# A change to a kernel

A Trainium2 kernel in raw Bass. Each change is traced through the code before it is run; then its result is given, and at the end why.

## The inputs

From the reference program:

~~~python
kernel_name = 'mk_xattn_ffn_d4_seqx_r8_2a48ef'
~~~

The reference program's inputs, by name, type and shape:

~~~text
x: float32 [4, 512, 128]
ctx_1024: float32 [4, 77, 128]
mask_Bx1xSxS2_bk1: bool [4, 1, 512, 77]
mask_BxS2_ik0: int32 [4, 77]
mask_1x1xSxS2_bk0: bool [1, 1, 512, 77]
L0_xattn_Wq: float32 [128, 128]
L0_xattn_bq: float32 [128]
L0_xattn_Wk: float32 [128, 128]
L0_xattn_bk: float32 [128]
L0_xattn_Wv: float32 [128, 128]
L0_xattn_bv: float32 [128]
L0_xattn_Wo: float32 [128, 128]
L0_xattn_bo: float32 [128]
L0_ffn_ln_gamma: float32 [128]
L0_ffn_ln_beta: float32 [128]
L0_ffn_gate_w: float32 [8, 128]
L0_ffn_w1: float32 [8, 256, 128]
L0_ffn_w2: float32 [8, 128, 256]
L1_xattn_q_w: float32 [128, 128]
L1_xattn_q_b: float32 [128]
L1_xattn_k_w: float32 [128, 128]
L1_xattn_k_b: float32 [128]
L1_xattn_v_w: float32 [128, 128]
L1_xattn_v_b: float32 [128]
L1_ffn_Wg: float32 [8, 128, 512]
L1_ffn_Wu: float32 [8, 128, 512]
L1_ffn_Wd: float32 [8, 512, 128]
L2_xattn_Wq: float32 [128, 128]
L2_xattn_Wk: float32 [128, 128]
L2_xattn_Wv: float32 [128, 128]
L2_xattn_Wo: float32 [128, 128]
L2_ffn_w1_shared: float32 [128, 512]
L2_ffn_w2_shared: float32 [512, 128]
L2_ffn_w1_routed: float32 [8, 128, 512]
L2_ffn_w2_routed: float32 [8, 512, 128]
L2_ffn_w_router: float32 [128, 8]
L3_xattn_gamma_media: float32 [128]
L3_xattn_beta_media: float32 [128]
L3_xattn_gamma_lat: float32 [128]
L3_xattn_beta_lat: float32 [128]
L3_xattn_Wq: float32 [128, 1024]
L3_xattn_bq: float32 [1024]
L3_xattn_Wkv: float32 [128, 2048]
L3_xattn_bkv: float32 [2048]
L3_xattn_Wo: float32 [1024, 128]
L3_xattn_bo: float32 [128]
L3_ffn_gate_w: float32 [128, 8]
L3_ffn_w1: float32 [8, 128, 512]
L3_ffn_w3: float32 [8, 128, 512]
L3_ffn_w2: float32 [8, 512, 128]
~~~

## The kernel

This version passes the check below. Parts that the changes do not touch are left out, as marked.

~~~python
import concourse.bass as bass
from concourse import mybir
from contextlib import ExitStack
PHASES = 8
B, S, D = 4, 512, 128
KC = 77
P = 128
NT = B * S // P
TB = 4
NB = NT // TB
EPS = 1e-5
NE = 8
# ... lines 13 to 15 left out
GW = HG * KC
# ... lines 17 to 21 left out
LH, LD = 8, 128
KEYS = S + KC
KP = KC + 1
XS = 4
# ... lines 26 to 28 left out
def build(nc, x_in, ctx_t, ctx_rows, mask0, mask1, mask2, attn_w, cols, rows, gates,
# ... lines 30 to 35 left out
    ds = bass.ds
    stack = ExitStack()
    with stack:
        def sb(name, shape, dt=f32):
            return stack.enter_context(nc.sbuf_tensor(name, shape, dt))
        def sem(name):
            return stack.enter_context(nc.semaphore(name))
        psum = stack.enter_context(nc.psum_tensor("psum", [P, 8 * 512], f32))
        def bank(n, width=512):
            return psum[:, n * 512:n * 512 + width]
        x = sb("x", [P, NT, D])
        xh = sb("xh", [P, NT * P], f32r)
        xl = sb("xl", [P, NT * P], f32r)
        xn = sb("xn", [P, NT, D])
# ... lines 50 to 52 left out
        stats = sb("stats", [P, NT, 6])
        mv = sb("mv", [P, NT, 2])
        vpe = sb("vpe", [P, NT])
        nhv = sb("nhv", [P, NT])
        seed = sb("seed", [P, NT], i32)
        rstd = sb("rstd", [P, NT])
        rtmp = sb("rtmp", [P, NT])
        rstd2 = sb("rstd2", [P, NT])
# ... lines 61 to 65 left out
        prows = sb("prows", [P, 3, D])
        worow = sb("worow", [1, D])
# ... lines 68 to 95 left out
        wraw = sb("wraw", [P, 3072])
        kf = wraw[:, 2560:2560 + B * KC]
        wh = sb("wh", [P, 3072], f32r)
# ... lines 99 to 113 left out
        logits = sb("logits", [P, NT, NE])
        lmax = sb("lmax", [P, NT])
        lsub = sb("lsub", [P, NT, NE])
        lexp = sb("lexp", [P, NT, NE])
        tri = sb("tri", [P, NE, NE])
        above = xn[:, 0:TB * 2, :].rearrange("p t d -> p (t d)").rearrange("p (t a b) -> p t a b", a=NE, b=NE)
        tied = xn[:, TB * 2:, :].rearrange("p t d -> p (t d)").rearrange("p (t a b) -> p t a b", a=NE, b=NE)
        rank = sb("rank", [P, NT, NE])
        xc = sb("xc", [P, 3 * LH + 5])
        xcur = sb("xcur", [P, 3, 2])
        crow = wraw[0:KC, 2048:2048 + B * D].rearrange("k (b d) -> k b d", b=B)
# ... lines 125 to 129 left out
        kxh = [wh[:, 1024 + s * 640:1024 + s * 640 + S + KP] for s in range(2)]
        kxl = [wh[:, 1024 + 2 * 640:1024 + 2 * 640 + S + KP], sb("kxl1", [P, S + KP], f32r)[:]]
# ... lines 132 to 137 left out
        xg = [shared[:, XS * 768 + s * 512:XS * 768 + (s + 1) * 512] for s in range(2)]
        oxh, oxl = [k[:, :, :].rearrange("p l k -> p (l k)")[:, 0:S] for k in (kh, kl)]
        wsum = sb("wsum", [P, NT])
        comb = sb("comb", [P, NT, NE])
        combT = xn[0:NE, :, :].rearrange("e t d -> e (t d)")
        one_rows = sb("one_rows", [NT, P])
        comb_dram = [nc.dram_tensor(f"comb_dram{n}", [NE + 1, NT * P], f32, kind="Internal").ap() for n in range(3)]
# ... lines 145 to 147 left out
        dve_step, act_step, pool_step = sem("dve_step"), sem("act_step"), sem("pool_step")
        xn_ready, xT_ps, xh_done, xl_done = sem("xn_ready"), sem("xT_ps"), sem("xh_done"), sem("xl_done")
        x_done = sem("x_done")
# ... lines 151 to 158 left out
        o_used, ont_ready, ot_done, out_ready, x_upd = (
            sem("o_used"), sem("ont_ready"), sem("ot_done"), sem("out_ready"), sem("x_upd"))
# ... lines 161 to 163 left out
        xg_ready, med_ready, med_ps, med_hi, med_lo, med_f = (
            sem("xg_ready"), sem("med_ready"), sem("med_ps"), sem("med_hi"), sem("med_lo"), sem("med_f"))
        x_split, x_split_hi, x_scaled = sem("x_split"), sem("x_split_hi"), sem("x_scaled")
        xw_in = [sem(f"xw_in{s}") for s in range(2)]
        pj_ps, pj_hi, pj_lo = sem("pj_ps"), sem("pj_hi"), sem("pj_lo")
        xs_ready, xs_max, x_exp, x_rec, x_norm = (
            sem("xs_ready"), sem("xs_max"), sem("x_exp"), sem("x_rec"), sem("x_norm"))
# ... lines 171 to 176 stand in the diff
            def __init__(self, eng, s):
                self.eng, self.sem, self.base, self.n = eng, s, 0, 0
            def link(self, ins):
                self.n += 1
                ins.then_inc(self.sem, 1)
                self.eng.wait_ge(self.sem, self.base + self.n)
# ... lines 183 to 188 left out
        def experts(name, index, route, w_dram, count, unroll, chunks, gated, func):
            f = Experts()
            f.name, f.index, f.route, f.w, f.E, f.U, f.nf, f.gated, f.func = (
                name, index, route, w_dram, count, unroll, chunks, gated, func)
            f.wc = chunks * P * (3 if gated else 2)
            f.iters = count // unroll
            f.NS = unroll * NB
            f.NK = f.NS * chunks
            f.w_in = [sem(f"{name}_w_in{s}") for s in range(unroll)]
            f.cb_in = [sem(f"{name}_cb_in{s}") for s in range(unroll)] if route is not None else None
            f.split = sem(f"{name}_split")
            f.wsplit_hi = sem(f"{name}_wsplit_hi")
# ... lines 201 to 204 left out
            f.hf_done = sem(f"{name}_hf_done")
            f.h_ready = sem(f"{name}_h_ready")
            f.h_used = sem(f"{name}_h_used")
            f.y_used = sem(f"{name}_y_used")
# ... lines 209 to 214 stand in the diff
        phases.append(("attn", 0))
        phases.append(("ffn", experts("f0", 1, 0, f0, NE, 2, 2, False, ACT.Gelu)))
        phases.append(("attn", 1))
        phases.append(("ffn", experts("f1", 3, None, f1, NE, 2, 4, True, ACT.Silu)))
        phases.append(("attn", 2))
        phases.append(("ffn", experts("f2", 5, 1, f2, NE + 1, 3, 4, False, ACT.Silu)))
        phases.append(("wide", None))
        phases.append(("ffn", experts("f3", 7, 2, f3, NE, 2, 4, True, ACT.Silu)))
        phases = phases[:PHASES]
        FF = {1: 0, 3: 1, 5: 2, 6: 3, 7: 4}
# ... lines 225 to 229 left out
        def _(sp):
            sp.dma_start(x[:], x_in.rearrange("b (t p) d -> p (b t) d", p=P)).then_inc(x_loaded, 16)
            sp.dma_start(ctxT[:], ctx_t).then_inc(ctx_loaded, 16)
            sp.dma_start(aw[:], attn_w).then_inc(ctx_loaded, 16)
            sp.dma_start(pcols[:], cols).then_inc(small_loaded, 16)
            sp.dma_start(prows[:, 0:2, :], bcast(rows[0:2, :], P, 0)).then_inc(small_loaded, 16)
            sp.dma_start(worow[:], rows[2:3, :]).then_inc(small_loaded, 16)
            sp.dma_start(xc[:], xcols).then_inc(small_loaded, 16)
            sp.dma_start(crow, ctx_rows.rearrange("b k d -> k b d")).then_inc(small_loaded, 16)
            sp.dma_start(gw[:], gates.rearrange("p (n e) -> p n e", n=3)).then_inc(small_loaded, 16)
            sp.dma_start(m0u, mask0.rearrange("b o (t p) k -> p (b o t) k", p=P)).then_inc(small_loaded, 16)
            sp.dma_start(m1i, bcast(mask1, P, 0)).then_inc(small_loaded, 16)
            sp.dma_start(m2u, mask2.rearrange("b o (t p) k -> p (b o t) k", p=P)).then_inc(small_loaded, 16)
            for kind, f in phases:
                if kind == "wide":
                    sp.wait_ge(x_done, 6)
                    with sp.Fori(0, LH // 2) as i:
                        for s in range(2):
                            sp.wait_ge(x_split, i * 2 + (s + 1))
                            sp.dma_start(wraw[:, s * 512:(s + 1) * 512],
                                         xw[ds(i * 2 + s, 1), :, :].rearrange("e p n -> p (e n)")
                                         ).then_inc(xw_in[s], 16)
                if kind != "ffn":
                    continue
                routed = f.route is not None
                if routed:
                    sp.wait_ge(combT_done, NB * (f.route + 1))
                    sp.dma_start(comb_dram[f.route][0:NE, :], combT[:]).then_inc(comb_stored, 16)
# ... lines 258 to 264 stand in the diff
                        sp.dma_start(wraw[:, s * f.wc:(s + 1) * f.wc],
                                     f.w[ds(i * f.U + s, 1), :, :].rearrange("e p n -> p (e n)")
                                     ).then_inc(f.w_in[s], 16)
                    for s in range(f.U if routed else 0):
                        sp.wait_ge(f.y_used, i * f.NS + (s + 1) * NB)
                        sp.dma_start(combs[s],
                                     comb_dram[f.route][ds(i * f.U + s, 1), :].broadcast_to([P, NT * P])).then_inc(f.cb_in[s], 16)
            sp.wait_ge(x_done, len(phases))
            sp.dma_start(out.rearrange("b (t p) d -> p (b t) d", p=P), x[:]).then_inc(out_stored, 16)
            sp.wait_ge(out_stored, 16)
        @block.gpsimd
        def _(pool):
# ... lines 277 to 308 left out
            for kind, f in phases:
                if kind == "attn":
                    l = f
                    pool.wait_ge(kl_done, l + 1)
                    with pool.Fori(0, 2) as i:
                        for s in range(2):
                            it = i + 2 * l
                            pool.wait_ge(s_ready, it * 32 + (CREDIT + 16 * (s + 1) - 32))
                            for src, dst in ((kh, kbh), (kl, kbl)):
                                ins = g.tensor_tensor(
                                    out=dst[s].rearrange("p (h k) -> p h k", h=H),
                                    in0=bcast(src[:, l, ds(i * 2 * KC + s * KC, KC)].bitcast(f32), H, 1),
                                    in1=bcast(hmask[:], KC, 2), op=ALU.mult)
                            ins.then_inc(kb_ready, 1)
                elif kind == "wide":
                    pool.sem_inc(x_split, 2)
                    pool.wait_ge(x_done, 6)
                    with pool.Fori(0, LH // 2) as i:
                        def split(s):
                            raw, w = wraw[:, s * 512:(s + 1) * 512], slice(s * 512, (s + 1) * 512)
                            pool.wait_ge(xw_in[s], i * 16 + 16)
                            pool.wait_ge(xy_ready, i * 8 + 4 * (s + 1))
                            pool.sem_inc(pool_turn, 1)
                            g.tensor_scalar(raw[:, 0:P], raw[:, 0:P], LD ** -0.5, 1.0, ALU.mult, ALU.mult
# ... lines 333 to 339 stand in the diff
                        split(0)
                        split(1)
                else:
# ... lines 343 to 356 stand in the diff
        @block.scalar
        def _(act):
            a = nc.scalar
            for l in range(3):
# ... lines 361 to 367 left out
            a.activation(mh.rearrange("p (b k) -> p b k", b=B)[:, :, 0:KC],
                         xg[0][:, 0:B * KC].rearrange("p (b k) -> p b k", b=B), ACT.Copy).then_inc(med_hi, 1)
            for n, (kind, f) in enumerate(phases):
                for b in range(NB):
                    if kind == "wide":
                        act.wait_ge(xg_ready, b + 1)
                    else:
                        act.wait_ge(xT_ps, NB * n + b + 1)
                    a.activation(xh[:, b * 512:(b + 1) * 512], xg[b % 2] if kind == "wide" else bank(b), ACT.Copy
                                 ).then_inc(xh_done, 1)
                if kind == "wide":
                    with act.Fori(0, LH // 2) as i:
# ... lines 380 to 416 left out
                        a.activation(xcur[:], xc[:, 0:3 * LH].rearrange("p (c h) -> p c h", h=LH)[:, :, ds(i * 2, 2)],
# ... lines 418 to 433 left out
                if kind == "attn":
                    l, lo = f, (0 if f == 0 else 1)
                    with act.Fori(0, 2) as i:
                        it, io = i + 2 * l, i + 2 * lo
                        def prep(s):
                            act.wait_ge(q_evac, it * 2 + (s + 1))
                            a.activation(qh[s][:], qf, ACT.Copy).then_inc(qh_done, 1)
                        def copy_pT(n):
                            act.wait_ge(pt_ready, it * 32 + (n + 1))
                            if n >= 2:
                                act.wait_ge(pv_done, it * 32 + (n - 1))
# ... lines 445 to 450 left out
                        for t in range(8 + 2):
# ... lines 452 to 458 left out
                            if t < 8:
                                act.wait_ge(s_used, it * 32 + (CREDIT + 4 * t + 4))
                                a.activation(probs[t % 2][:, :, 0:GW], shifted[t % 2][:], ACT.Exp
                                             ).then_inc(p_ready, 1)
                        act.wait_ge(x_upd, it * 8 + 8)
                if kind == "ffn":
                    if f.route is not None:
                        act.wait_ge(lsub_ready, f.route + 1)
                        a.activation(lexp[:], lsub[:], ACT.Exp).then_inc(lexp_ready, 1)
                        for b in range(NB):
                            act.wait_ge(combT_ps, NB * f.route + b + 1)
# ... lines 470 to 495 left out
        def _(dve):
# ... lines 497 to 499 left out
            v.tensor_scalar(maskneg[:, 0], m0u, NEG, None, ALU.mult)
            st.link(v.tensor_scalar(m1f, m1i, 0.0, None, ALU.is_gt))
            v.tensor_reduce(seen[:], m1f, AX.X, ALU.min)
            for b in range(B):
                v.tensor_scalar(maskneg[:, 1, b * TB:(b + 1) * TB], bcast(m1f[:, b], TB, 1), NEG, None, ALU.mult)
            for b in range(B):
                ins = v.tensor_scalar(maskneg[:, 2, b * TB:(b + 1) * TB], m2u, -NEG, NEG, ALU.mult, ALU.add)
            st.link(ins)
            st.link(v.tensor_scalar(seen[:], seen[:], -1.0, 1.0, ALU.mult, ALU.add))
            st.link(v.reciprocal(rden[:, 0:B], seen[:]))
            v.tensor_tensor(seen[:], seen[:], rden[:, 0:B], ALU.mult).then_inc(mask_done, 1)
            dve.wait_ge(ctx_loaded, 32)
            dve.wait_ge(consts, 1)
            for l, c in enumerate((0, 2, None)):
# ... lines 514 to 516 left out
                if c is None:
                    ins = v.tensor_scalar(kf, bank(0, B * KC), HD ** -0.5, None, ALU.mult)
                else:
                    ins = v.tensor_scalar(kf, bank(0, B * KC), pcols[:, c + 1:c + 2], HD ** -0.5,
                                          ALU.add, ALU.mult)
                ins.then_inc(k_free, 1)
                dve.wait_ge(v_ps, l + 1)
                v.tensor_tensor(vall[:, l, :].rearrange("k (b d) -> k b d", b=B),
                                bank(1)[0:KC, :].rearrange("k (b d) -> k b d", b=B),
                                bcast(prows[0:KC, l, :], B, 1), ALU.add).then_inc(v_done, 1)
                dve.wait_ge(kh_done, l + 1)
                v.tensor_tensor(kl[:, l, :], kf, kh[:, l, :].bitcast(f32), ALU.subtract).then_inc(kl_done, 1)
            dve.wait_ge(wq_hi, 1)
            for l, c in enumerate((0, 4, 7)):
                ins = v.tensor_tensor(wql[:, l * P:(l + 1) * P], aw[:, c * P:(c + 1) * P],
                                      wqh[:, l * P:(l + 1) * P].bitcast(f32), ALU.subtract)
            ins.then_inc(wq_lo, 1)
            dve.wait_ge(small_loaded, 16 * 9)
            st.link(v.tensor_scalar(gwg[:], gw[:, 0, :], pcols[:, 4:5], None, ALU.mult))
            v.tensor_copy(gh[:, 0, :], gwg[:])
            st.link(v.tensor_copy(gh[:, 1:3, :], gw[:, 1:3, :]))
            v.tensor_tensor(gl[:, 0, :], gwg[:], gh[:, 0, :].bitcast(f32), ALU.subtract)
            st.link(v.tensor_tensor(gl[:, 1:3, :], gw[:, 1:3, :], gh[:, 1:3, :].bitcast(f32), ALU.subtract))
            st.link(v.memset(betaB[:], 1.0))
            v.tensor_scalar(betaB[:], betaB[:], pcols[:, 5:6], None, ALU.mult).then_inc(gate_ps, 1)
            def rsqrt(dst, var, scale=None, rows=slice(0, P)):
                if scale is not None:
                    st.link(v.tensor_tensor(vpe[rows, :], var, scale, ALU.mult))
                    st.link(v.tensor_tensor(vpe[rows, :], vpe[rows, :], scale, ALU.mult))
                    var = vpe[rows, :]
                st.link(v.tensor_scalar(vpe[rows, :], var, EPS, None, ALU.add))
                v.tensor_scalar(nhv[rows, :], vpe[rows, :], -0.5, None, ALU.mult)
                st.link(v.tensor_scalar(seed[rows, :], vpe[rows, :].bitcast(i32), 1, None, ALU.arith_shift_right))
                st.link(v.tensor_scalar(dst.bitcast(i32), seed[rows, :], -1.0, 1597463007.0, ALU.mult, ALU.add))
                for _ in range(3):
# ... lines 552 to 564 stand in the diff
                ins = v.bn_stats(stats[KB, b, :], crow[:, b, :])
            st.link(ins)
            st.link(v.memset(mv[:], 1.0))
            for b in range(B):
                ins = v.bn_aggr(mv[KB, b, :], stats[KB, b, :])
            st.link(ins)
            rsqrt(rstd[KB, :], mv[KB, :, 1], rows=KB)
            for b in range(B):
                ins = v.tensor_scalar(crow[:, b, :], crow[:, b, :], mv[KB, b, 0:1], rstd[KB, b:b + 1],
                                      ALU.subtract, ALU.mult)
            ins.then_inc(med_ready, 1)
            st.link(v.memset(media[:].bitcast(f32), 0.0))
            st.link(v.tensor_scalar(xc[:, 0:LH], xc[:, 0:LH], LD ** -0.5, None, ALU.mult))
            dve.wait_ge(med_ps, 1)
            v.tensor_scalar(xg[0][:, 0:B * KC], bank(2, B * KC), xc[:, 3 * LH + 1:3 * LH + 2],
                            xc[:, 3 * LH + 2:3 * LH + 3], ALU.mult, ALU.add).then_inc(med_f, 1)
            dve.wait_ge(med_hi, 1)
            mid = [m.rearrange("p (b k) -> p b k", b=B)[:, :, 0:KC] for m in (mh, ml)]
            v.tensor_tensor(mid[1], xg[0][:, 0:B * KC].rearrange("p (b k) -> p b k", b=B), mid[0].bitcast(f32),
                            ALU.subtract).then_inc(med_lo, 1)
# ... lines 585 to 593 stand in the diff
                rsqrt(rstd[:], mv[:, :, 1])
# ... lines 595 to 618 stand in the diff
                        dve.sem_inc(s_used, CREDIT)
                    for s in range(2):
                        st.link(v.memset(probs[s][:, :, GW:GWP], 0.0))
                    per = 8 * (4 + 1) + (8 if l == 1 else 0)
                    with dve.Fori(0, 2) as i:
                        st.enter(i, per)
                        it, io = i + 2 * l, i + 2 * lo
                        def prep(s):
                            dve.wait_ge(q_ps, it * 2 + (s + 1))
                            if s:
                                dve.wait_ge(q_ready, it * 2 + s)
                            if l < 2:
                                ins = v.tensor_scalar(qf, bank(7), pcols[:, 2 * l:2 * l + 1], None, ALU.add)
# ... lines 632 to 634 left out
                            dve.wait_ge(qh_done, it * 2 + (s + 1))
                            v.tensor_tensor(ql[s][:], qf, qh[s][:].bitcast(f32), ALU.subtract).then_inc(q_ready, 1)
                            dve.wait_ge(vx_ps, it * 2 + (s + 1))
                            v.tensor_tensor(
                                vx[s][:, :, :, 0:HD].rearrange("r j h d -> r (j h) d"),
                                bank(7)[0:CH, 0:NCH * D].rearrange("r (n d) -> r n d", d=HD),
                                bcast(cmask[:].rearrange("r j g h -> r (j g h)"), HD, 2),
                                ALU.mult).then_inc(vx_ready, 1)
                        def shift(n):
                            dve.wait_ge(s_ready, it * 32 + (CREDIT + n + 1))
                            s3 = bank(n % 2, GW).rearrange("p (h k) -> p h k", h=HG)
                            st.link(v.tensor_reduce(smax[:, n % 2, :], s3, AX.X, ALU.max))
                            v.tensor_tensor(shifted[(n // 4) % 2][:, n % 4, :].rearrange("p (h k) -> p h k", h=HG),
                                            s3, bcast(smax[:, n % 2, :], KC, 2), ALU.subtract).then_inc(s_used, 1)
                        def norm(t):
                            dve.wait_ge(pv_done, it * 32 + (4 * t + 4))
                            o3 = bank(4 + t % 2, H * VC).rearrange("p (h c) -> p h c", h=H)
                            st.link(v.reciprocal(rden[:], o3[:, :, HD:VC].rearrange("p h c -> p (h c)")))
                            if l == 1:
                                st.link(v.tensor_scalar(rden[:], rden[:], seen[:, ds(2 * i + (t // 4), 1)], None, ALU.mult))
                            if t >= 2 and l != 1:
                                dve.wait_ge(ont_ready, io * 8 + (t - 1))
                            ins = v.tensor_tensor(onorm[t % 2][:], o3[:, :, 0:HD], bcast(rden[:], HD, 2), ALU.mult)
                            ins.then_inc(o_used, 1)
                            if l == 1:
                                dve.wait_ge(o_used, it * 8 + (t + 1))
# ... lines 661 to 672 stand in the diff
                                if t >= 2:
# ... lines 674 to 684 stand in the diff
                    st.link(v.memset(yacc, 0.0))
                    st.link(v.tensor_scalar(yacc, yacc, xc[:, 3 * LH:3 * LH + 1], None, ALU.add))
                    with dve.Fori(0, LH // 2) as i:
                        def part_low(u, part):
                            s, w = u % 2, i * 8 + u
                            dve.wait_ge(pj_hi, w * 4 + (part + 1))
                            add, sub = ALU.add, ALU.subtract
                            if part == 0:
                                ins = v.scalar_tensor_tensor(ql[s][:], bank(0), xc[:, ds(i * 2 + u // NB, 1)],
                                                             qh[s][:].bitcast(f32), add, sub)
                            elif part == 1:
                                ins = v.scalar_tensor_tensor(kxl[s][:, 0:S], bank(0),
                                                             xc[:, ds(i * 2 + (u // NB + LH), 1)],
                                                             kxh[s][:, 0:S].bitcast(f32), add, sub)
                            elif part == 2:
                                v.scalar_tensor_tensor(kxl[s][:, S:S + KP], bank(0, KP),
                                                       xc[:, ds(i * 2 + (u // NB + LH), 1)],
                                                       kxh[s][:, S:S + KP].bitcast(f32), add, sub)
# ... lines 703 to 712 left out
                        def inverse(m):
# ... lines 714 to 719 left out
                            v.tensor_scalar(xdiag[m % XS], ident[:], xrd[:, z], None, ALU.mult).then_inc(x_norm, 1)
                        def turned_low(m):
# ... lines 722 to 725 left out
                            v.tensor_tensor(lo, bank(6).rearrange("p (j q) -> p j q", j=4), hi.bitcast(f32),
                                            ALU.subtract)
                            hi, lo = [xp5[u % 2][p][0:KC, qt * P:(qt + 1) * P] for p in range(2)]
                            v.tensor_tensor(lo, bank(7)[0:KC, 0:P], hi.bitcast(f32), ALU.subtract
                                            ).then_inc(xt_lo, 1)
                        def attended_low(u):
                            dve.wait_ge(xo_hi, i * 8 + (u + 1))
                            v.scalar_tensor_tensor(oxl, bank(1), xc[:, ds(i * 2 + (u // NB + 2 * LH), 1)],
                                                   oxh.bitcast(f32), ALU.add, ALU.subtract).then_inc(xo_lo, 1)
                        def add_out(u):
# ... lines 736 to 739 left out
                            v.tensor_tensor(yb, yb, bank(1), ALU.add).then_inc(xy_used, 1)
                        for part in range(4):
                            part_low(0, part)
                        for u in range(8 + 2):
                            for qt in range(4):
# ... lines 745 to 751 left out
                                if u < 7:
                                    part_low(u + 1, qt)
                                if 1 <= u < 9 and qt == 3:
                                    attended_low(u - 1)
# ... lines 756 to 762 stand in the diff
                            rsqrt(rstd2[:], mv[:, :, 1], rstd[:])
                        dve.wait_ge(lg_ps, f.route + 1)
                        lp = bank(4, NT * NE).rearrange("p (t e) -> p t e", e=NE)
                        if f.route == 0:
                            v.tensor_copy(gbias[:], bank(4)[:, 256:256 + NE])
                            st.link(v.tensor_tensor(logits[:], lp, bcast(rstd2[:], NE, 2), ALU.mult))
                            st.link(v.tensor_tensor(logits[:], logits[:], bcast(gbias[:], NT, 1), ALU.add))
# ... lines 770 to 772 left out
                        v.tensor_tensor(lsub[:], logits[:], bcast(lmax[:], NE, 2), ALU.subtract).then_inc(lsub_ready, 1)
                        mine, other = bcast(logits[:], NE, 3), bcast(logits[:], NE, 2)
                        st.link(v.tensor_tensor(tied[:], other, mine, ALU.is_equal))
                        st.link(v.tensor_tensor(tied[:], tied[:], bcast(tri[:], NT, 1), ALU.mult))
                        st.link(v.tensor_tensor(above[:], other, mine, ALU.is_gt))
                        st.link(v.tensor_tensor(above[:], above[:], tied[:], ALU.add))
                        st.link(v.tensor_reduce(rank[:], above[:], AX.X, ALU.add))
                        st.link(v.tensor_scalar(rank[:], rank[:], 2.0, None, ALU.is_lt))
                        dve.wait_ge(lexp_ready, f.route + 1)
                        st.link(v.tensor_tensor(comb[:], lexp[:], rank[:], ALU.mult))
                        st.link(v.tensor_reduce(wsum[:], (lexp if f.route == 0 else comb)[:], AX.X, ALU.add))
                        st.link(v.reciprocal(wsum[:], wsum[:]))
                        v.tensor_tensor(comb[:], comb[:], bcast(wsum[:], NE, 2), ALU.mult).then_inc(comb_ready, 1)
                    if f.gated:
                        dve.sem_inc(f.hf_done, 2)
                    dve.sem_inc(f.h_ready, 4)
                    dve.sem_inc(f.y_used, f.NS)
                    if f.route is not None:
                        dve.wait_ge(comb_stored, 32 * (f.route + 1))
                    st.link(v.memset(yacc, 0.0))
                    with dve.Fori(0, f.iters) as i:
                        st.enter(i, f.NS if f.route is not None else 0)
                        def low(k):
                            if f.gated:
                                dve.wait_ge(f.g_used, i * f.NK + (k + 3))
                                dve.wait_ge(f.u_ready, i * f.NK + (k + 1))
                                v.tensor_tensor(h_bank(f, k), act_out[k % 2][:], h_bank(f, k), ALU.mult
                                                ).then_inc(f.hf_done, 1)
                        def finish_low(k):
                            dve.wait_ge(f.hh_done, i * f.NK + (k + 1))
                            ins = v.tensor_tensor(hl[k % 4], h_bank(f, k), hh[k % 4].bitcast(f32), ALU.subtract)
                            ins.then_inc(f.h_ready, 1)
                        def result(s):
                            dve.wait_ge(f.h_used, i * f.NK + (f.NK + (s + 1) * f.nf))
                            if s:
# ... lines 808 to 814 stand in the diff
                                st.link(v.tensor_tensor(y, y, combs[e][:, sl], ALU.mult))
                            v.tensor_tensor(yacc[:, sl], yacc[:, sl], y, ALU.add).then_inc(f.y_used, 1)
                        done = 0
                        for k in range(f.NK + 1):
                            if k < f.NK:
# ... lines 820 to 826 stand in the diff
                            result(done)
# ... lines 828 to 834 stand in the diff
            def mm3(dst, lh, ll, rh, rl, start=True, stop=True):
                mm(dst, ll, rh, start=start, stop=False)
                mm(dst, lh, rl, start=False, stop=False)
                return mm(dst, lh, rh, start=False, stop=stop)
            pe.wait_ge(ctx_loaded, 32)
            for l, (ck, cv) in enumerate(((1, 2), (5, 6), (8, 9))):
# ... lines 841 to 845 left out
                for b in range(B):
                    ins = mm(bank(1)[0:KC, b * D:(b + 1) * D], ctxT[:, b * KC:(b + 1) * KC],
# ... lines 848 to 850 left out
            pe.wait_ge(v_done, 3)
            pe.wait_ge(consts, 1)
            pe.wait_ge(med_ready, 1)
            for b in range(B):
# ... lines 855 to 867 stand in the diff
                for b in range(NB):
                    pe.wait_ge(xn_ready, NB * n + b + 1)
                    for t in range(TB):
                        ins = nc.tensor.transpose(bank(b)[:, t * P:(t + 1) * P], xn[:, b * TB + t, :], ident[:])
                    ins.then_inc(xT_ps, 1)
                if kind == "attn":
# ... lines 874 to 878 left out
                    pe.wait_ge(xl_done, NB * (n + 1))
                    with pe.Fori(0, 2) as i:
                        it, io = i + 2 * l, i + 2 * lo
                        def prep(s):
                            if s:
                                pe.wait_ge(vx_ready, it * 2 + s)
                            cur = ds(i * 1024 + s * 512, 512)
                            w = slice(l * P, (l + 1) * P)
                            mm3(bank(7), wqh[:, w], wql[:, w], xh[:, cur], xl[:, cur]).then_inc(q_ps, 1)
                            pe.wait_ge(q_evac, it * 2 + (s + 1))
                            for j in range(NCH):
                                ins = mm(bank(7)[0:CH, j * D:(j + 1) * D], spreadp[:, j * CH:(j + 1) * CH],
                                         vall[:, l, ds(i * 2 * D + s * D, D)], start=True, stop=True)
                            ins.then_inc(vx_ps, 1)
                        def scores(n):
                            t, gr = n // 4, n % 4
                            s, tq = t // 4, t % 4
                            if tq == 0 and gr == 0:
                                pe.wait_ge(q_ready, it * 2 + (s + 1))
                                pe.wait_ge(kb_ready, it * 2 + (s + 1))
                            pe.wait_ge(s_used, it * 32 + (CREDIT + n - 1))
                            q = slice(tq * P, (tq + 1) * P)
                            w = slice(gr * GW, (gr + 1) * GW)
                            dst = bank(n % 2, GW)
                            mm3(dst, qh[s][:, q], ql[s][:, q], kbh[s][:, w], kbl[s][:, w], stop=False)
                            mm(dst.rearrange("p (h k) -> p h k", h=HG), identb[:],
                               maskneg[:, l, ds(i * 8 + t, 1), :].broadcast_to([P, HG, KC]),
                               start=False, stop=True).then_inc(s_ready, 1)
                        def transp(n):
                            t, gr = n // 4, n % 4
                            if gr == 0:
                                pe.wait_ge(p_ready, it * 8 + (t + 1))
                            if n >= 2:
                                pe.wait_ge(pt_done, it * 32 + (n - 1))
# ... lines 913 to 916 left out
                        def values(n):
                            t, gr = n // 4, n % 4
                            if t % 4 == 0 and gr == 0:
                                pe.wait_ge(vx_ready, it * 2 + (t // 4 + 1))
                            if gr == 0 and t >= 2:
                                pe.wait_ge(o_used, it * 8 + (t - 1))
                            pe.wait_ge(pt_done, it * 32 + (n + 1))
# ... lines 924 to 929 left out
                        def turn(t):
                            pe.wait_ge(o_used, it * 8 + (t + 1))
                            if t >= 1:
                                pe.wait_ge(x_upd, it * 8 + t)
# ... lines 934 to 959 left out
                        pe.wait_ge(x_upd, it * 8 + 8)
                elif kind == "wide":
                    pe.wait_ge(xl_done, NB * (n + 1))
                    pe.sem_inc(xy_ready, 8)
                    with pe.Fori(0, LH // 2) as i:
# ... lines 965 to 967 left out
                        def project(u, part):
# ... lines 969 to 983 left out
                            else:
                                for t in range(TB):
                                    tt = slice(b * S + t * P, b * S + (t + 1) * P)
                                    ins = mm3(bank(0)[:, t * P:(t + 1) * P], xh[:, tt], xl[:, tt], *wt(u, 2))
# ... lines 988 to 1028 left out
                        for u in range(8 + 2):
                            for qt in range(4):
# ... lines 1031 to 1036 left out
                                    attend(u - 1, (4, 0))
                                if 1 <= u < 9 and qt == 3:
                                    attend(u - 1, (1, 2, 3))
                                if u < 7:
                                    project(u + 1, qt)
# ... lines 1042 to 1054 stand in the diff
                            ins = mm(bank(4)[:, 256:256 + NE], betaB[:], gw[:, 0, :], start=True, stop=True)
                        ins.then_inc(lg_ps, 1)
                        pe.wait_ge(comb_ready, r + 1)
                        for b in range(NB):
                            for t in range(TB):
                                ins = nc.tensor.transpose(bank(4 + b)[0:NE, t * P:(t + 1) * P],
                                                          comb[:, b * TB + t, :], ident[:])
# ... lines 1062 to 1064 left out
                    with pe.Fori(0, f.iters) as i:
                        def up(k):
                            s, c = k // f.nf, k % f.nf
# ... lines 1068 to 1072 left out
                            if f.gated:
# ... lines 1074 to 1076 left out
                            mm3(bank(k % 2 if f.gated else k % 4), wh[:, w], wl[:, w], xh[:, tk], xl[:, tk]).then_inc(f.g_ready, 1)
                            if f.gated:
                                w = slice(w.start + f.nf * P, w.stop + f.nf * P)
                                pe.wait_ge(f.h_ready, i * f.NK + (k + 1))
                                mm3(bank(H_BANKS[k % 4]), wh[:, w], wl[:, w], xh[:, tk], xl[:, tk]).then_inc(f.u_ready, 1)
                        def down(k):
                            s, c = k // f.nf, k % f.nf
# ... lines 1084 to 1092 stand in the diff
                            ins.then_inc(f.h_used, 1)
                        for k in range(f.NK + LAG):
                            if k < f.NK:
# ... lines 1096 to 1102 stand in the diff
    import numpy as _np
    import concourse.bacc as _bacc
    from concourse import mybir as _mybir
    from concourse.bass_utils import run_bass_kernel_spmd as _run
# ... lines 1107 to 1141 left out
    for name, a in packed.items():
        a = _np.ascontiguousarray(a)
        arrays[f"in_{name}_dram"] = a
        args.append(nc.dram_tensor(f"in_{name}_dram", a.shape, _mybir.dt.from_np(a.dtype), kind="ExternalInput").ap())
    for i, (shape, dtype) in enumerate(_OUTS):
        dt = _mybir.dt.from_np(_np.dtype(dtype))
        args.append(nc.dram_tensor(f"out_{i}_dram", shape, dt, kind="ExternalOutput").ap())
# ... lines 1149 to 1151 left out
~~~

## The check

Each version is built for the chip and then run in the instruction-level simulator with its race detector on. The run must end, and the outputs must be finite and agree with the reference within bounds. A version can fail by a data race, a semaphore race, a deadlock, NaN or inf, wrong values, a read of memory that it has not written, or a refusal by the build. The simulator fills memory that was never written with NaN and refuses most reads of bytes that still belong to an earlier tile. The race detector takes semaphore waits and drains, with what follows from them, as order. Queue order serves between TensorE's matmuls and transposes, except in the row-tile case below; on another engine it does not order a compute instruction's write after an earlier compute instruction's read, whatever the distance. It also counts as data races, when nothing orders them, two engines on one PSUM bank and 32-partition quadrant, reads included; two matmuls from different row tiles of one tiling mode into one bank and quadrant; and two Pool instructions in which different Q7 cores both read or both write the same 16 partitions, the cores being counted from each operand's start partition. A wait on an engine's compute instruction covers its earlier compute instructions. Most reads of SBUF or PSUM bytes last written under another tensor's name are refused, padding included.

## Change 1, to the kernel above

~~~diff
--- before.py
+++ after.py
@@ -171,6 +171,7 @@
         xt_ready, xt_hi, xt_lo = sem("xt_ready"), sem("xt_hi"), sem("xt_lo")
         xo_ready, xo_hi, xo_lo, xy_ready, xy_used = (
             sem("xo_ready"), sem("xo_hi"), sem("xo_lo"), sem("xy_ready"), sem("xy_used"))
+        stats_done = sem("stats_done")
         yT_ps, x_added, pool_turn, act_turn, xcur_ready = (
             sem("yT_ps"), sem("x_added"), sem("pool_turn"), sem("act_turn"), sem("xcur_ready"))
         class Steps:
@@ -209,6 +210,10 @@
             return f
         LAG = 3
         H_BANKS = (2, 3, 6, 7)
+        def weights_free(f):
+            return 7 if f.index == 7 else f.index - 1
+        def y_banks(f):
+            return 2 if f.gated else 4
         def h_bank(f, k):
             return bank(H_BANKS[k % 4] if f.gated else k % 4)
         phases = []
@@ -258,7 +263,7 @@
                     sp.dma_start(comb_dram[f.route][NE, :].rearrange("(a n) -> a n", n=P), one_rows[:]).then_inc(comb_stored, 16)
                     sp.wait_ge(comb_stored, 32 * (f.route + 1))
                 if f.index > 1:
-                    sp.wait_ge(x_done, 7 if f.index == 7 else f.index - 1)
+                    sp.wait_ge(x_done, weights_free(f))
                 with sp.Fori(0, f.iters) as i:
                     for s in range(f.U):
                         sp.wait_ge(f.split, i * f.U + (s + 1))
@@ -333,7 +338,7 @@
                                             ).then_inc(x_scaled, 1)
                             pool.wait_ge(x_scaled, i * 2 + (s + 1))
                             pool.sem_inc(pool_turn, 1)
-                            g.tensor_copy(wh[:, w], raw).then_inc(x_split_hi, 1)
+                            g.tensor_scalar(wh[:, w], raw, 1.0, 1.0, ALU.mult, ALU.mult).then_inc(x_split_hi, 1)
                             pool.wait_ge(x_split_hi, i * 2 + (s + 1))
                             g.tensor_tensor(out=wl[:, w], in0=raw, in1=wh[:, w].bitcast(f32),
                                             op=ALU.subtract).then_inc(x_split, 1)
@@ -343,14 +348,14 @@
                     for s in range(f.U):
                         pool.sem_inc(f.split, 1)
                     if f.index > 1:
-                        pool.wait_ge(x_done, 7 if f.index == 7 else f.index - 1)
+                        pool.wait_ge(x_done, weights_free(f))
                     with pool.Fori(0, f.iters) as i:
                         for s in range(f.U):
                             sl = slice(s * f.wc, (s + 1) * f.wc)
                             pool.wait_ge(f.w_in[s], i * 16 + 16)
                             pool.wait_ge(f.h_used, i * f.NK + (s + 1) * NB * f.nf)
                             pool.sem_inc(pool_turn, 1)
-                            g.tensor_copy(wh[:, sl], wraw[:, sl]).then_inc(f.wsplit_hi, 1)
+                            g.tensor_scalar(wh[:, sl], wraw[:, sl], 1.0, 1.0, ALU.mult, ALU.mult).then_inc(f.wsplit_hi, 1)
                             pool.wait_ge(f.wsplit_hi, i * f.U + (s + 1))
                             g.tensor_tensor(out=wl[:, sl], in0=wraw[:, sl], in1=wh[:, sl].bitcast(f32),
                                             op=ALU.subtract).then_inc(f.split, 1)
@@ -552,13 +557,19 @@
                     st.link(v.tensor_tensor(rtmp[rows, :], dst, dst, ALU.mult))
                     st.link(v.tensor_tensor(rtmp[rows, :], rtmp[rows, :], nhv[rows, :], ALU.mult))
                     st.link(v.scalar_tensor_tensor(dst, rtmp[rows, :], 1.5, dst, ALU.add, ALU.mult))
-            def back_to_x(nth):
+            def block_stats(b, added):
+                dve.wait_ge(x_added, added)
+                for t in range(TB):
+                    v.bn_stats(stats[:, b * TB + t, :], x[:, b * TB + t, :]).then_inc(stats_done, 1)
+            def back_to_x(nth, banks):
                 for b in range(NB):
                     dve.wait_ge(yT_ps, NB * nth + b + 1)
                     xb = x[:, b * TB:(b + 1) * TB, :]
-                    v.tensor_tensor(xb, xb, bank(6 + b % 2).rearrange("p (t d) -> p t d", d=D), ALU.add
+                    v.tensor_tensor(xb, xb, bank(banks[b]).rearrange("p (t d) -> p t d", d=D), ALU.add
                                     ).then_inc(x_added, 1)
-                dve.wait_ge(x_added, NB * (nth + 1))
+                    if b:
+                        block_stats(b - 1, NB * nth + b)
+                block_stats(NB - 1, NB * (nth + 1))
                 dve.sem_inc(x_done, 1)
             KB = slice(0, KC)
             for b in range(B):
@@ -585,9 +596,12 @@
             dve.wait_ge(med_lo, 1)
             dve.wait_ge(x_loaded, 16)
             for n, (kind, f) in enumerate(phases):
-                for t in range(NT):
-                    ins = v.bn_stats(stats[:, t, :], x[:, t, :])
-                st.link(ins)
+                if n == 0:
+                    for t in range(NT):
+                        ins = v.bn_stats(stats[:, t, :], x[:, t, :])
+                    st.link(ins)
+                else:
+                    dve.wait_ge(stats_done, NT * n)
                 for t in range(NT):
                     ins = v.bn_aggr(mv[:, t, :], stats[:, t, :])
                 st.link(ins)
@@ -595,24 +609,27 @@
                 if kind == "wide":
                     rsqrt(rstd2[:], mv[:, :, 1], rstd[:])
                     st.link(v.tensor_tensor(rstd[:], rstd[:], rstd2[:], ALU.mult))
-                for t in range(NT):
-                    ins = v.tensor_scalar(xn[:, t, :], x[:, t, :], mv[:, t, 0:1], rstd[:, t:t + 1],
-                                          ALU.subtract, ALU.mult)
-                    if t % TB == TB - 1:
-                        ins.then_inc(xn_ready, 1)
-                for b in range(NB if kind == "wide" else 0):
-                    dve.wait_ge(xT_ps, NB * n + b + 1)
-                    if b >= 2:
-                        dve.wait_ge(xl_done, NB * n + b - 1)
-                    v.tensor_scalar(xg[b % 2], bank(b), xc[:, 3 * LH + 3:3 * LH + 4],
-                                    xc[:, 3 * LH + 4:3 * LH + 5], ALU.mult, ALU.add).then_inc(xg_ready, 1)
+                def normalise(b):
+                    for t in range(b * TB, (b + 1) * TB):
+                        ins = v.tensor_scalar(xn[:, t, :], x[:, t, :], mv[:, t, 0:1], rstd[:, t:t + 1],
+                                              ALU.subtract, ALU.mult)
+                    ins.then_inc(xn_ready, 1)
+                def x_low(b):
+                    if kind == "wide":
+                        dve.wait_ge(xT_ps, NB * n + b + 1)
+                        if b >= 2:
+                            dve.wait_ge(xl_done, NB * n + b - 1)
+                        v.tensor_scalar(xg[b % 2], bank(b), xc[:, 3 * LH + 3:3 * LH + 4],
+                                        xc[:, 3 * LH + 4:3 * LH + 5], ALU.mult, ALU.add).then_inc(xg_ready, 1)
                     dve.wait_ge(xh_done, NB * n + b + 1)
-                    v.tensor_tensor(xl[:, b * 512:(b + 1) * 512], xg[b % 2],
+                    v.tensor_tensor(xl[:, b * 512:(b + 1) * 512], xg[b % 2] if kind == "wide" else bank(b),
                                     xh[:, b * 512:(b + 1) * 512].bitcast(f32), ALU.subtract).then_inc(xl_done, 1)
-                for b in range(NB if kind != "wide" else 0):
-                    dve.wait_ge(xh_done, NB * n + b + 1)
-                    v.tensor_tensor(xl[:, b * 512:(b + 1) * 512], bank(b), xh[:, b * 512:(b + 1) * 512].bitcast(f32),
-                                    ALU.subtract).then_inc(xl_done, 1)
+                normalise(0)
+                normalise(1)
+                for b in range(NB):
+                    x_low(b)
+                    if b + 2 < NB:
+                        normalise(b + 2)
                 if kind == "attn":
                     l, lo = f, (0 if f == 0 else 1)
                     if l == 0:
@@ -661,12 +678,16 @@
                                 xt = x[:, ds(i * 8 + t, 1), :]
                                 v.tensor_tensor(xt, xt, onorm[t % 2][:].rearrange("p h d -> p (h d)").unsqueeze(1),
                                                 ALU.add).then_inc(x_upd, 1)
+                        def tile_stats(t):
+                            dve.wait_ge(x_upd, it * 8 + (t + 1))
+                            v.bn_stats(stats[:, ds(i * 8 + t, 1), :].rearrange("p t c -> p (t c)"),
+                                       x[:, ds(i * 8 + t, 1), :].rearrange("p t c -> p (t c)")).then_inc(stats_done, 1)
                         def update(t):
                             dve.wait_ge(out_ready, io * 8 + (t + 1))
                             xt = x[:, ds(i * 8 + t, 1), :]
                             v.tensor_tensor(xt, xt, bank(6)[:, P:2 * P].unsqueeze(1), ALU.add).then_inc(x_upd, 1)
                         prep(0)
-                        for t in range(8 + 2):
+                        for t in range(8 + (2 if l != 1 else 1)):
                             if t == 2:
                                 prep(1)
                             if t < 8:
@@ -674,11 +695,15 @@
                                     dve.wait_ge(p_ready, it * 8 + (t - 1))
                                 for gr in range(NG):
                                     shift(4 * t + gr)
+                            if l == 1 and 2 <= t:
+                                tile_stats(t - 2)
                             if 1 <= t < 9:
                                 norm(t - 1)
+                            if t >= 3 and l != 1:
+                                tile_stats(t - 3)
                             if t >= 2 and l != 1:
                                 update(t - 2)
-                        dve.wait_ge(x_upd, it * 8 + 8)
+                        tile_stats(7)
                     st.leave(2)
                     dve.sem_inc(x_done, 1)
                 elif kind == "wide":
@@ -756,7 +781,7 @@
                                 if u >= 2 and qt == 0:
                                     add_out(u - 2)
                         dve.wait_ge(xy_used, i * 8 + 8)
-                    back_to_x(FF[6])
+                    back_to_x(FF[6], (6, 7, 6, 7))
                 else:
                     if f.route is not None:
                         if f.route == 0:
@@ -808,7 +833,7 @@
                                 dve.wait_ge(f.y_used, i * f.NS + (f.NS + s))
                             e, b = s // NB, s % NB
                             sl = slice(b * 512, (b + 1) * 512)
-                            y = bank(4 + s % 2)
+                            y = bank(4 + s % y_banks(f))
                             if f.route is not None:
                                 if b == 0:
                                     dve.wait_ge(f.cb_in[e], i * 16 + 16)
@@ -820,7 +845,7 @@
                                 low(k)
                             if k >= 1:
                                 finish_low(k - 1)
-                            if k > f.nf * (done + 1) + LAG:
+                            if k >= f.nf * (done + 1) + LAG:
                                 result(done)
                                 done += 1
                         while done < f.NS:
@@ -828,7 +853,7 @@
                             done += 1
                         dve.wait_ge(f.y_used, i * f.NS + 2 * f.NS)
                     st.leave(f.iters)
-                    back_to_x(FF[f.index])
+                    back_to_x(FF[f.index], (6, 7, 6, 7) if f.gated else (4, 5, 6, 7))
         @block.tensor
         def _(pe):
             mm = nc.tensor.matmul
@@ -855,13 +880,13 @@
                 ins = nc.tensor.transpose(bank(2)[:, b * KC:(b + 1) * KC], crow[:, b, :], ident[0:KC, 0:KC])
             ins.then_inc(med_ps, 1)
             pe.wait_ge(med_lo, 1)
-            def yacc_back(nth, ready):
+            def yacc_back(nth, banks, ready):
                 for b in range(NB):
                     ready(b)
-                    if b >= 2:
+                    if banks[b] in banks[:b]:
                         pe.wait_ge(x_added, NB * nth + b - 1)
                     for t in range(TB):
-                        ins = nc.tensor.transpose(bank(6 + b % 2)[:, t * P:(t + 1) * P],
+                        ins = nc.tensor.transpose(bank(banks[b])[:, t * P:(t + 1) * P],
                                                   yacc[:, (b * TB + t) * P:(b * TB + t + 1) * P], ident[:])
                     ins.then_inc(yT_ps, 1)
             for n, (kind, f) in enumerate(phases):
@@ -1042,13 +1067,16 @@
                                 if u >= 2 and qt == 0:
                                     out_product(u - 2)
                         pe.wait_ge(xy_used, i * 8 + 8)
-                    yacc_back(FF[6], lambda b: None)
+                    yacc_back(FF[6], (6, 7, 6, 7), lambda b: None)
                 else:
-                    pe.wait_ge(xl_done, NB * (n + 1))
-                    if f.route is not None:
+                    if f.route is None:
+                        pe.wait_ge(xl_done, NB * (n + 1))
+                    else:
                         pe.wait_ge(gate_ps, 1)
                         r = f.route
                         for t in range(NT):
+                            if t % TB == 0:
+                                pe.wait_ge(xl_done, NB * n + t // TB + 1)
                             tk = slice(t * P, (t + 1) * P)
                             ins = mm3(bank(4)[:, t * NE:(t + 1) * NE], xh[:, tk], xl[:, tk], gh[:, r, :], gl[:, r, :])
                         if r == 0:
@@ -1084,9 +1112,9 @@
                             e = s // NB
                             o = e * f.wc + (2 if f.gated else 1) * f.nf * P + c * P
                             if c == 0:
-                                pe.wait_ge(f.y_used, i * f.NS + (f.NS + s - 1))
+                                pe.wait_ge(f.y_used, i * f.NS + (f.NS + s - y_banks(f) + 1))
                             pe.wait_ge(f.h_ready, i * f.NK + (k + 5))
-                            dst = bank(4 + s % 2)
+                            dst = bank(4 + s % y_banks(f))
                             mm(dst, wl[:, o:o + P], hh[k % 4], start=(c == 0), stop=False)
                             mm(dst, wh[:, o:o + P], hl[k % 4], start=False, stop=False)
                             ins = mm(dst, wh[:, o:o + P], hh[k % 4], start=False, stop=(c == f.nf - 1))
@@ -1096,7 +1124,7 @@
                                 up(k)
                             if k >= LAG:
                                 down(k - LAG)
-                    yacc_back(FF[f.index],
+                    yacc_back(FF[f.index], (6, 7, 6, 7) if f.gated else (4, 5, 6, 7),
                               lambda b: pe.wait_ge(f.y_used, f.NS * (f.iters + 1) - (NB - 1 - b)))
 _OUTS = [((4, 512, 128), 'float32')]
 def kernel(**inputs):
~~~

### Trace

**1. Hunks in order.**
- Semaphore `stats_done` added.
- Helpers `weights_free(f)` and `y_banks(f)` added (2 gated, 4 not).
- SP and Pool: `weights_free` replaces the inline x_done target. Pool: two copies `wraw` to `wh` become `tensor_scalar` by 1.0 twice.
- DVE: `block_stats` added. `back_to_x` takes `banks`.
- Phase start: bn_stats only for n == 0, otherwise a wait on `stats_done`.
- xn/xl production interleaved as `normalise` and `x_low` (xn, xl, xg, banks 0-3).
- Attention loop: `tile_stats`, a shorter range for l == 1, the last x_upd wait replaced.
- FFN: y bank rotation, `result` one step earlier, `yacc_back` banks, the gate's xl_done wait split by block.

**2. Helpers and Pool.** `return 7 if f.index == 7 else f.index - 1` is the old expression, so x_done targets are unchanged. `g.tensor_scalar(wh[:, w], raw, 1.0, 1.0, ALU.mult, ALU.mult)` has SBUF operands only. The wide branch already issues a Pool tensor_scalar in that form on `raw`, and Pool already writes f32r into `wl` from a float32 computation. Multiplying by one twice preserves the value before the same output conversion. Increments `x_split_hi` and `wsplit_hi` stay on the instruction, and the following waits remain. Operands start at partition 0, so each core keeps its own partitions.

**3. Does every phase add 16 to `stats_done`?** The wait is `NT * n`, so 16, 32, up to 112.
- Attention, l = 0 or 2: t runs 0..9. `tile_stats(t-3)` at t = 3..9 gives tiles 0..6, then `tile_stats(7)`. That is 8, times 2 trips, so 16.
- l = 1: t runs 0..8. `tile_stats(t-2)` at t = 2..8 gives 0..6, plus tile 7. Again 16. The dropped t = 9 trip held nothing for l = 1: `norm` needs t < 9 and `update` needs l != 1.
- FFN and wide: `block_stats` for b = 0,1,2 inside the loop and 3 after it, four tiles each, so 16.
- Phase 0's initial bn_stats carry no `stats_done` and use `st.link`. The counts agree.

**4. Are the statistics taken from the finished x?** `tile_stats(t)` waits `x_upd >= it*8 + (t+1)`. For l = 2, i = 1, it = 5; tile 0 waits 41, met by `update(0)` at t = 2, while the stats stand at t = 3. For tile 6 at t = 9, `update(6)` was issued at t = 8. `update(7)` stands at t = 9, before the closing `tile_stats(7)`, whose wait is it*8+8, the removed one. For l = 1, `norm(t-2)` ran at step t-1, before `tile_stats(t-2)`. No wait stands ahead of its own producer.

In `back_to_x`, after adding block b, `block_stats(b - 1, NB * nth + b)` waits for blocks 0..b-1. The final call waits `NB * (nth + 1)`, the old wait, before `x_done`. Output DMA still follows the last add.

**5. Overwrites of `stats`, `mv` and `x` on DVE.** A later bn_stats writes rows read by this phase's bn_aggr. That bn_aggr batch ends with `st.link(ins)`, whose wait covers earlier aggregations. A later bn_aggr overwrites `mv` read by the previous `normalise`; `dve.wait_ge(stats_done, NT * n)` waits for later DVE instructions and so covers those reads. The same wait covers x reads by bn_stats before a next phase's update. The current phase's `normalise` reads of x are followed by linked memsets (`probs` or `yacc`) before any update. The Trainium skill's Vector page says its drain does not make a same-engine read-after-write safe; here each of these overwrites has a semaphore wait.

Operands: `stats[:, ds(i * 8 + t, 1), :].rearrange("p t c -> p (t c)")` is six contiguous floats, and x gives 128. The outer index reaches 15 of 16. Merging a dimension of one leaves the partitions in dim 0.

**6. Can interleaved normalisation deadlock or overwrite?** DVE order is N0, N1, L0, N2, L1, N3, L2, L3. PE transposes b = 0 and 1 from the first two `xn_ready` counts; ACT then meets `xh_done` for L0, which releases N2; L1 releases N3. PE's ordered waits for blocks 2 and 3 therefore proceed.

For wide, L0 waits xT_ps, writes xg[0], and ACT raises xh_done. L2 reuses xg[0] after xl_done count NB*n+1 and after L0 had already waited for ACT's read. xg[1] is likewise safe at L3. Bank b is read by DVE after ACT's xh_done outside wide; in wide only DVE reads it. PE is then on another bank.

**7. Earlier gate matmuls.** At t = 0,4,8,12 PE waits NB*n+1 through NB*n+4, exactly before reading that block of xh and xl. Bank 4 is separate from banks 0-3 used by x_low. Older DVE readers precede this phase's `xn_ready`; ACT's precede its xh_done, which precedes xl_done. The last wait equals the old NB*(n+1), so `up(0)` still follows all xl reads of banks 0-3. The ungated-by-route f1 keeps the full wait.

**8. Four y banks.** Non-gated h uses banks 0-3, y uses 4-7. NS is 8 for f0 and 12 for f2, both multiples of 4. PE waits `i*NS + NS + s - 3`. For f0, i = 0, s = 0: 5, met by the initial 8. At s = 4: 9, meaning result(0), the previous bank 4 reader, finished. At i = 1, s = 0: 13; result(4) of trip 0 makes 8+5 = 13. Last s = 7, i = 3: 24+8+4 = 36, result(3) of that trip. For f2, i = 1, s = 0: 21, and old s = 8 produces 12+9 = 21. Gated targets reduce to the old NS+s-1.

Are banks 6 and 7 still holding combT? `down(0)` needs h_ready 5, therefore finish_low(0), after DVE's `comb_stored` wait, itself after combT evacuation. That question closes.

**9. Does the earlier `result` hang?** For nf = 2, result(0) moves to DVE step 5. It needs down(1), at PE step 4 after up(4). DVE has issued finish_low through k = 4, whereas down(1) needs only finish_low(1) (h_ready 6). Middle: result(3) at step 11 needs down(7) at PE step 10, and finish_low(10) is already issued. For nf = 4, result(0) at step 7 needs down(3) at PE step 6; gated low(7) itself already needed up(7), later on PE. Remaining results drain in the while loop. Routed `cb_in` for trip i depends on trip i-1's y_used, so it introduces no cycle.

**10. Return banks.** For non-gated, yacc_back block b waits `NS*(iters+1)-(3-b)`, the final result of that block. That result also read bank 4+b (NS divisible by 4), so transpose and last reader are ordered. With tuple (4,5,6,7) no bank repeats, so dropping the x_added wait is sound; DVE reads the matching `banks[b]` after yT_ps. With (6,7,6,7), b = 2,3 retain waits for counts 1 and 2. Subsequent phase uses follow DVE's adds through xn_ready.

**11. Forecast.** No fault follows from the printed lines. The riskiest access is the transpose or y product reusing banks 4-7; it closes at `i * f.NS + (f.NS + s - y_banks(f) + 1)` and the yacc_back y_used target. A residual doubt is the builder's acceptance of bn_stats at a register offset, where no printed rule objects. The forecast is a pass.

Verdict before the run: it passes the check (chance of passing: 90 in 100).

### Result

The version passed the check.

## Why change 1 passed

A near version failed with a data race:

~~~text
PsumBankConflict: PSUM bank conflict (core 0): PE WRITE(psum) and the earlier DVE WRITE(psum) both use PSUM bank 6, partitions 0-31, and nothing orders them: the earlier instruction is DVE instruction #539 and engine PE is only synchronized with DVE instructions through #538.
Prior Instruction I-1630 : DVE TensorTensor wait:S[f0_y_used]>=R[DVE_tmp_1627] out=[dt.float32@psum_set+3072:[[4096, 128], [1, 512]]] in=[dt.float32@psum_set+3072:[[4096, 128], [1, 512]], dt.float32@shared_set+3072:[[6144, 128], [1, 512]]] op=AluOpType.mult  update:S[dve_step]++1
[cut]
~~~

From that version to this one (the hunks that bear on the fault; 3 others are left out):

~~~diff
--- before.py
+++ after.py
@@ -562,9 +562,9 @@
                 for t in range(TB):
                     v.bn_stats(stats[:, b * TB + t, :], x[:, b * TB + t, :]).then_inc(stats_done, 1)
-            def back_to_x(nth):
+            def back_to_x(nth, banks):
                 for b in range(NB):
                     dve.wait_ge(yT_ps, NB * nth + b + 1)
                     xb = x[:, b * TB:(b + 1) * TB, :]
-                    v.tensor_tensor(xb, xb, bank(6 + b % 2).rearrange("p (t d) -> p t d", d=D), ALU.add
+                    v.tensor_tensor(xb, xb, bank(banks[b]).rearrange("p (t d) -> p t d", d=D), ALU.add
                                     ).then_inc(x_added, 1)
                     if b:
@@ -854,5 +854,5 @@
                         dve.wait_ge(f.y_used, i * f.NS + 2 * f.NS)
                     st.leave(f.iters)
-                    back_to_x(FF[f.index])
+                    back_to_x(FF[f.index], (6, 7, 6, 7) if f.gated else (4, 5, 6, 7))
         @block.tensor
         def _(pe):
@@ -881,11 +881,11 @@
             ins.then_inc(med_ps, 1)
             pe.wait_ge(med_lo, 1)
-            def yacc_back(nth, ready):
+            def yacc_back(nth, banks, ready):
                 for b in range(NB):
                     ready(b)
-                    if b >= 2:
+                    if banks[b] in banks[:b]:
                         pe.wait_ge(x_added, NB * nth + b - 1)
                     for t in range(TB):
-                        ins = nc.tensor.transpose(bank(6 + b % 2)[:, t * P:(t + 1) * P],
+                        ins = nc.tensor.transpose(bank(banks[b])[:, t * P:(t + 1) * P],
                                                   yacc[:, (b * TB + t) * P:(b * TB + t + 1) * P], ident[:])
                     ins.then_inc(yT_ps, 1)
@@ -1125,5 +1125,5 @@
                             if k >= LAG:
                                 down(k - LAG)
-                    yacc_back(FF[f.index],
+                    yacc_back(FF[f.index], (6, 7, 6, 7) if f.gated else (4, 5, 6, 7),
                               lambda b: pe.wait_ge(f.y_used, f.NS * (f.iters + 1) - (NB - 1 - b)))
 _OUTS = [((4, 512, 128), 'float32')]
~~~

Most fragile is the rotation to four y banks. `y_banks(f)` puts ungated results in `bank(4 + s % y_banks(f))`, banks 4-7, while `yacc_back` reuses PSUM for its transposes.

Block b waits only for y_used `f.NS * (f.iters + 1) - (NB - 1 - b)`. For f0 that is 37 at b = 0: the last trip's result(4), bank 4. The tuple `(4, 5, 6, 7)` sends block 0 to that bank; block b always lands on bank 4+b, whose last reader the wait covers.

The near version transposed into `bank(6 + b % 2)`. Block 0 then wrote bank 6 while result(6) could still be multiplying there. The message names PE WRITE against a DVE mult with output at psum+3072, which is 6 × 512. The writer is likely block 0's transpose. PE synchronized through #538 fits the last `finish_low(15)`, which `down(15)` awaits at h_ready and which DVE issues just before result(6).

The deciding rule is the check's: two engines on one bank and quadrant need order. The Trainium skill's PSUM page says the same of the hardware. Gated phases keep y in banks 4 and 5 and use banks 6 and 7 for h; the h_ready waits of `down` cover DVE's last use of h there, and x_added guards the reuse between blocks.

The trace in hindsight. Step 10 decided it: the block's y_used target and the bank 4+b match, which is exactly what the near version lacked. Step 8's recounted waits (9, 13, 36 for f0; 21 for f2) hold, as do step 9's result steps 5, 11 and 7. Step 3's sixteen increments per phase also recount.

The result settles the doubt in step 11 about bn_stats at a register offset: the build accepted it. Steps touching ACT's evacuation of combT rest partly on left-out lines. Behaviour on a chip was not run.

To carry over. When accumulators rotate over more PSUM banks, check every later user of the added banks: its existing wait must cover the last reader of the bank it now writes, not merely the data it reads.
